# A change to a kernel

A Trainium2 kernel in raw Bass. Each change is traced through the code before it is run; then its result is given, and at the end why.

## The inputs

From the reference program:

~~~python
kernel_name = 'mk_metaformer_d1_conv_nchw512_r4_4e329b'
~~~

The reference program's inputs, by name, type and shape:

~~~text
x: float32 [4, 128, 32, 32]
L0_conv_w_scale1: float32 [32, 128, 1, 1]
L0_conv_gn1_g: float32 [32]
L0_conv_gn1_b: float32 [32]
L0_conv_w_cata: float32 [9, 32, 3, 3]
L0_conv_w_catb: float32 [9, 32, 3, 3]
L0_conv_w_catc: float32 [9, 32, 3, 3]
L0_conv_w_catd: float32 [9, 32, 3, 3]
L0_conv_w_scale2: float32 [32, 160, 1, 1]
L0_conv_gn2_g: float32 [32]
L0_conv_gn2_b: float32 [32]
L0_conv_w_scale3: float32 [128, 32, 1, 1]
L0_conv_gn3_g: float32 [128]
L0_conv_gn3_b: float32 [128]
L0_ffn_gate_w: float32 [8, 128]
L0_ffn_w1: float32 [8, 512, 128]
L0_ffn_b1: float32 [8, 512]
L0_ffn_w2: float32 [8, 128, 512]
L0_ffn_b2: float32 [8, 128]
~~~

## The kernel

This version passes the check below. Parts that the changes do not touch are left out, as marked.

~~~python
from contextlib import ExitStack
import concourse.bass as bass
import numpy as np
from concourse import mybir
from concourse.alu_op_type import AluOpType as ALU
ACT = mybir.ActivationFunctionType
F32 = mybir.dt.float32
F16 = mybir.dt.float16
I32 = mybir.dt.int32
U32 = mybir.dt.uint32
AX_X = mybir.AxisListType.X
P = 128
B, C, HH, WW = 4, 128, 32, 32
HW = HH * WW
T = B * HW
CI = 32
KK = 9
DILS = (1, 4, 8, 12)
ND = len(DILS)
PAD = max(DILS)
WP = HH + 2 * PAD
HALF = HW // 2
RH = HH // 2
PT = HW // P
TT = T // P
E, HID = 8, 512
HC = HID // P
NQ = 2 * TT
STEP = 2 * P
NJ = (2 * T + E * (STEP - 1)) // STEP
HT = TT // 2
KA = -(-(T - E * (STEP - 1)) // STEP)
QA = KA * STEP // P
LN_C_EPS, GN_EPS, LN_T_EPS = 1e-6, 1e-5, 1e-5
SX = 2.0 ** 7
SW = 2.0 ** 8
SF = 2.0 ** 12
COLS = {}
def _cols():
    at = 0
    for name, n in (("gn", 6), ("w1", CI), ("gate", E), ("wcat", KK * ND * KK), ("w2", 5 * CI),
                    ("w3", C), ("ident", P), ("avg", P), ("group", P), ("fold", 4 * KK), ("iota8", E),
                    ("count", NJ), ("row", 1)):
        COLS[name] = (at, at + n)
        at += n
    return at
NS = _cols()
WX = {"w1": (0, HID), "w2": (HID, 2 * HID), "b1": (2 * HID, 2 * HID + HC), "b2": (2 * HID + HC, 2 * HID + HC + 1)}
NWX = WX["b2"][1]
# ... lines 50 to 55 left out
    def put(name, value, rows=P):
        a, b = COLS[name]
        c32[:rows, a - base:b - base] = value
# ... lines 59 to 81 left out
def build(nc, x, small, c16, experts, out):
    ctx = ExitStack()
    with ctx:
        def sb(name, shape, dt=F32):
            return ctx.enter_context(nc.sbuf_tensor(name, shape, dt))
        def sem(name):
            return ctx.enter_context(nc.semaphore(name))
        X = sb("X", [P, T])
        prm = sb("prm", [P, NS])
        k16 = sb("k16", [P, NC16], F16)
        SCR = sb("SCR", [P, 2 * TT * C + STEP])
        RG = sb("RG", [P, P + E])
        WC1 = sb("WC1", [P, CI])
        WCS = sb("WCS", [P, 2, KK * ND * KK], F16)
        WCB = sb("WCB", [P, KK, ND, P // 2], F16)
        W2B = sb("W2B", [P, 5, P])
        MV = sb("MV", [P, 4, HW])
        MSQ, VAR, LOG = MV[:, 0, :], MV[:, 1, :], MV[:, 2:4, :]
        Z = sb("Z", [P, HW])
        RX = sb("RX", [P, 2 * WP * WP])
        XD = RX[:, 0:WP * WP].rearrange("p (h w) -> p h w", w=WP)
        XP = [RX[:, (2 + i) * WP * WP // 2:(3 + i) * WP * WP // 2].bitcast(F16).rearrange("p (h w) -> p h w", w=WP)
              for i in range(2)]
        HI = [slice(0, P // 2), slice(P // 2, P)]
        LO = HI[::-1]
        XTL = RX[:, 0:TT * (C + E)].rearrange("p (t n) -> p t n", t=TT)
        st = sb("st", [P, 2, 6])
        aff = sb("aff", [P, 16])
        FE = sb("FE", [P, 2, PT * B * KK])
        mx = sb("mx", [P, ND, PT * B])
        FHL = sb("FHL", [P, ND, PT * B * KK, 2], F16)
        FT = sb("FT", [P, ND, HW], F16)
        PRF = sb("PRF", [P, 8 * HW + STEP])
        PR = PRF[:, 0:8 * HW].rearrange("p (a n) -> p a n", a=8)
        DIRECT = MV[:, 0:2, :]
        SUM1, SUM2, RING, OWN = PR[:, 0:2, :], PR[:, 2:4, :], PR[:, 4:7, :], PR[:, 7, :]
        R3 = PR[:, 0:4, :]
        NROW = C
        XN = SCR[:, TT * C:TT * C + TT * NROW].rearrange("p (t n) -> p t n", n=NROW)
        XSQ = PR[:, 0:T // HW, :].rearrange("p a n -> p (a n)")
        Y2 = Z
        Y3_BANK = (0, 2, 6, 4)
        Y3_AGAIN = 0
        TOKEN_BANK = (5, 2, 3)
        OHN, RUN = 16, 4
        NRUN = OHN // RUN
        OHR = sb("OHR", [P, 2 * TT * P], F16)[:, :].rearrange("p (m i r n) -> p m i r n", i=NRUN, r=P, n=RUN)
        QB = NQ - QA
        OHQ_A = WCB[:, :, :, :].rearrange("p a b c -> p (a b c)")[:, 0:3 * TT * QA].rearrange(
# ... lines 131 to 133 left out
        OHQ_B = PRF[:, ohq_at:raw_at].bitcast(F16).rearrange("p (m v i q n) -> p m v i q n", v=2, i=NRUN, q=QB, n=RUN)
        def one_hot_q(buffer, m):
            if buffer is OHQ_A:
                return OHQ_A[:, m, 2, :, :, :]
            n = OHN * QB // 2
            raw = PRF[:, raw_at + m * n:raw_at + (m + 1) * n] if m < 3 else Z[:, 0:n]
            return raw.bitcast(F16).rearrange("p (i q n) -> p i q n", i=NRUN, n=RUN)
        WIDE = RX[:, TT * (C + E):2 * WP * WP].bitcast(F16)
        IOTA_R = WIDE[:, 0:P * RUN].rearrange("p (r n) -> p r n", n=RUN)
        YIN = SCR[:, 0:2 * TT * C].rearrange("p (t j c) -> p t j c", j=2, c=C)
        CMB = PR[:, 0:2, :].rearrange("p s (i n) -> p s i n", n=C)
        OUT = PR[:, 2:4, :]
# ... lines 146 to 159 left out
        NL = NJ - KA
# ... lines 161 to 167 left out
        NR = 8
        NWE = 4
        GX = RX[:, 0:NR * C].rearrange("p (r n) -> p r n", r=NR)
        YS = RX[:, NR * C:2 * NR * C].rearrange("p (r n) -> p r n", r=NR)
        WE = sb("WE", [P, NWE, NWX])
        XTA, YTA = SCR, PRF
        GF = MV[:, 2:4, :]
        GY = MV[:, 0, :].rearrange("p (s n) -> p s n", n=C)
        PS = ctx.enter_context(nc.psum_tensor("PS", [P, 8, 512], F32))
        xr = nc.dram_tensor("token_rows", [T, NROW], F32).ap()
        xra = nc.dram_tensor("first_token_rows", [T // 2, NROW], F32).ap()
        yr = nc.dram_tensor("expert_rows", [2 * T, C], F32).ap()
        def prm_(name):
            a, b = COLS[name]
            return prm[:, a:b]
        def k16_(name):
            a, b = C16[name]
            return k16[:, a:b]
        def bank(i, n=512):
            return PS[:, i, 0:n]
        def banks2(i):
            return PS[:, i:i + 2, :].rearrange("p a n -> p (a n)")
        def tap_view(t, d, k, r0=0, rows=HH):
            oy, ox = PAD + d * (k // 3 - 1) + r0, PAD + d * (k % 3 - 1)
            return t[:, oy:oy + rows, ox:ox + WW]
        def plane(v):
            return v.rearrange("p (h w) -> p h w", w=WW)
# ... lines 195 to 220 left out
        gn3v_done, gn3s_done, gn3a_done = sem("gn3v_done"), sem("gn3s_done"), sem("gn3a_done")
        r3_done, x1_done = sem("r3_done"), [sem(f"x1_done{b}") for b in range(B // 2)]
        late_sums_done = sem("late_sums_done")
        tok_done, tokc_done = sem("tok_done"), sem("tokc_done")
# ... lines 225 to 228 left out
        mask_done, rank_done = sem("mask_done"), sem("rank_done")
# ... lines 230 to 246 left out
        PLAN = ('SsDssEsss', 'SsDssEsss', 'SsDssEsss', 'SPsPsDsPE')
        NPR = ND * KK
        def of_kind(kinds, n):
            return sum(1 for m in range(n) if PLAN[m // KK][m % KK] in kinds)
        FB_BANK = (2, 3, 4)
        LOWER_FILTERS_BANK = 4
        ROWS_OF = ((0, RH + DILS[0]), (RH + DILS[0], HH))
        def product_buffer(n):
            d, kind = n // KK, PLAN[n // KK][n % KK]
            return {"S": SUM2[:, d % 2, :], "D": SUM1[:, d % 2, :], "E": OWN, "s": RING[:, of_kind("s", n) % 3, :],
                    "P": DIRECT[:, of_kind("P", n) % 2, :]}[kind]
        TOP = 3
        SOFTMAX_STEPS = (0, 1, 2, 3, 4, 6)
        FILTERS_AT = 2 * TOP + 8
        LOGITS_AT = (8, 9, 9, 10, 11, 12, 12, 13, 14)
        FIRST_FILTERS_AFTER = 5
        ACCUMULATE = []
# ... lines 264 to 273 left out
        def accumulated(d, what):
            return 2 + [a[1:] for a in ACCUMULATE].index((d, what, 1))
        NPAIR = NQ // 2
        OLAG = 1
        FIRST_OUT = 4
        FIRST_SCATTERS = 2
        ONES_AT = {2: (0,), 3: (1, 2, 3)}
        ONE_HOTS_AT = {3: (0,)}
        ONE_HOTS_EARLY_AT = {4: (1, 2, 3)}
        def complete(m):
            def with_first(k):
                if m <= k:
                    return STEP * m
                r, rest = m - k, 2 * T - STEP * k
                return STEP * m - max(min((STEP - 1) * f, STEP * r - rest // E * f) for f in range(E))
            if m >= NJ:
                return 2 * T
            return min(with_first(k) for k in range(KA, T // STEP + 1))
        LAST_WRITE = [min(m for m in range(NJ + 1) if complete(m) >= STEP * (k + 1)) for k in range(NPAIR)]
        def turned_out_by(j):
            begun = (j + 8) // 2 if j < NPAIR - 3 else (NPAIR + 4) // 2 + 3 * (j - NPAIR + 4) // 2
            return min(begun, sum(1 for m in LAST_WRITE if m <= j - OLAG))
        def turned_by(j):
            if j < 0:
                return 1
            return min(NPAIR, j + 3) if j > KA - 3 else min(KA, j + 3)
        def part(j, name):
            a, b = WX[name]
            return WE[:, j % NWE, a:b]
        def first_layer(j, c):
            at = (c % 2) * STEP
            return PS[:, 2 + 2 * (j % 2) + c // 2, at:at + STEP]
        IN, OUT_T = PS[:, 0, 0:STEP], PS[:, 1, 0:STEP]
        def second_layer(j):
            return PS[:, 6 if j < KA else 6 + j % 2, 0:STEP]
        def column(engine, j):
            return nc.values_load(ati[0:1, 1, j:j + 1], engines=(engine,), min_val=0, max_val=2 * T - 1,
                                  skip_runtime_bounds_check_because="a step begins at a slot of its expert")
        def load_outputs(engine, b, h):
            t0 = b * PT + h * PT // 2
            engine.dma_start(YIN[:, t0:t0 + PT // 2, :, :].rearrange("p t c n -> p (t c n)"),
                             yr.rearrange("(p t) n -> p (t n)", t=2 * TT)[:, 2 * t0 * C:2 * (t0 + PT // 2) * C]
                             ).then_inc(y_in[2 * b + h], 16)
        block = ctx.enter_context(nc.Block())
        @block.sync
        def _(sp):
            sp.dma_start(prm[:, :], small).then_inc(small_in, 16)
            for b in (1, 3):
                sp.dma_start(X[:, b * HW:(b + 1) * HW], x[b]).then_inc(x_in[b], 16)
            def store_rows(b):
                sp.wait_ge(xn_done, PT * (b + 1))
                if b < B // 2:
                    sp.dma_start(xra.rearrange("(p t) n -> p t n", t=HT)[:, b * PT:(b + 1) * PT, :],
                                 XN[:, b * PT:(b + 1) * PT, :]).then_inc(first_rows_out[b], 16)
                sp.dma_start(xr.rearrange("(p t) n -> p t n", t=TT)[:, b * PT:(b + 1) * PT, :],
                             XN[:, b * PT:(b + 1) * PT, :]).then_inc(rows_out[b], 16)
            def take_expert(j):
                if j == KA:
                    sp.wait_ge(steps_done, 2)
                if j >= NWE:
                    sp.wait_ge(yt_done, j - NWE + 1)
                e = nc.values_load(ati[0:1, 0, j:j + 1], engines=(mybir.EngineType.SP,), min_val=0, max_val=E - 1,
                                   skip_runtime_bounds_check_because="a count of experts passed, or an expert's number")
                sp.dma_start(WE[:, j % NWE, :], experts[:, bass.ds(e, 1), :].rearrange("p e n -> p (e n)")
                             ).then_inc(w_in[j % NWE], 16)
# ... lines 339 to 354 left out
            for b in range(B):
                for h in range(2):
                    sp.wait_ge(fin_done, 2 * b + h + 1)
                    sp.dma_start(out[b][:, h * HALF:(h + 1) * HALF],
                                 OUT[:, b % 2, h * HALF:(h + 1) * HALF]).then_inc(out_done[b], 16)
            for b in range(B):
                sp.wait_ge(out_done[b], 32)
# ... lines 362 to 375 left out
            def chain(ins):
                steps[0] += 1
                ins.then_inc(pool_step, 1)
                pool.wait_ge(pool_step, steps[0])
# ... lines 380 to 400 left out
            def gather(q):
                if q >= NR and q % 2 == 0:
                    pool.wait_ge(xt_done, (q - NR) // 2 + 1)
                    pool.sem_inc(pool_held, 1)
                nc.gpsimd.indirect_dma_start(GX[:, q % NR, :], None, xra if q < QA else xr, bass.IndirectOffsetOnAxis(
                    ap=dsti[:, 0, q:q + 1].bitcast(U32), axis=0)).then_inc(g_in[q % NR], 16)
            def scatter(q):
                if q % 2 == 0:
                    pool.wait_ge(ys_done, q // 2 + 1)
                    pool.sem_inc(pool_held, 1)
                nc.gpsimd.indirect_dma_start(yr, bass.IndirectOffsetOnAxis(ap=dsti[:, 1, q:q + 1].bitcast(U32), axis=0),
                                             YS[:, q % NR, :], None).then_inc(y_out[q % NR], 16)
# ... lines 413 to 439 left out
        def _(act):
            steps = [0]
            def inverse_std(out_, var, done):
                steps[0] += 1
                nc.scalar.activation(out_, var, ACT.Ln).then_inc(ln_done, 1)
                act.wait_ge(ln_done, steps[0])
                nc.scalar.activation(out_, out_, ACT.Exp, scale=-0.5).then_inc(done, 1)
            nc.scalar.preload_act_table_set("natural_log_exp_and_others")
            for b in (0, 2):
                act.dma_start(X[:, b * HW:(b + 1) * HW], x[b]).then_inc(x_in[b], 16)
            act.dma_start(k16[:, :], c16).then_inc(c16_in, 16)
            for b in range(B):
# ... lines 452 to 454 left out
            for h in range(2):
                act.wait_ge(mean_done, h + 1)
                nc.scalar.activation(MSQ[:, h * HALF:(h + 1) * HALF], bank(h), ACT.Square).then_inc(mean2_done, 1)
            for h in range(2):
                act.wait_ge(var_done, h + 1)
# ... lines 460 to 471 left out
            def evacuate_logits(d):
                if d >= 2:
                    act.wait_ge(tlog_done, d - 1)
                for h in range(2):
                    if d == 0 and h == 0:
                        act.wait_ge(upper_logit_done, 1)
                    else:
                        act.wait_ge(logit_done, d + 1)
                    nc.scalar.activation(LOG[:, d % 2, h * HALF:(h + 1) * HALF], PS[:, h, :],
                                         ACT.Copy, scale=1.0 / (SX * SW)).then_inc(log_done, 1)
            def exponential(d):
                act.wait_ge(fsub_done, d + 1)
                nc.scalar.activation(FE[:, d % 2, :], FE[:, d % 2, :], ACT.Exp).then_inc(fexp_done, 1)
                act.wait_ge(fn_done, d + 1)
                nc.scalar.activation(FHL[:, d, :, 0], FE[:, d % 2, :], ACT.Copy).then_inc(fhi_done, 1)
            def evacuate_filters(d):
                parts = [(ft_done, ftc_done, 5, slice(0, HW))]
                if d == 0:
                    parts = [(upper_ft_done, upper_ftc_done, 5, slice(0, HALF)),
                             (ft_done, ftc_done, LOWER_FILTERS_BANK, slice(HALF, HW))]
                for turned_, copied, b, s in parts:
                    act.wait_ge(turned_, d + 1)
                    nc.scalar.activation(FT[0:8 * KK, d, s], PS[0:8 * KK, b, :].bitcast(F16)[:, s], ACT.Copy).then_inc(copied, 1)
            for d in range(ND):
                evacuate_logits(d)
# ... lines 497 to 508 left out
            nc.scalar.activation(R3[:, 3, :], banks2(Y3_BANK[last]), ACT.Square, scale=HW ** -0.5,
                                 accum_out=mv3[:, 1, last:B]).then_inc(last_stats_done, 1)
            act.wait_ge(gn3v_done, 1)
            inverse_std(mv3[:, 5, :], mv3[:, 4, :], gn3s_done)
            act.wait_ge(gn3a_done, 1)
            def relu3(b, halves):
                if b == B - 1:
                    act.wait_ge(y3_done, 2 * B + 2)
                n = HW // halves
                y3 = banks2(Y3_AGAIN if b == B - 1 else Y3_BANK[b])
                for h in range(halves):
                    nc.scalar.activation(R3[:, b, h * n:(h + 1) * n], y3[:, h * n:(h + 1) * n], ACT.Relu,
                                         bias=mv3[:, 8, b:b + 1], scale=mv3[:, 7, b:b + 1]).then_inc(r3_done, 2 // halves)
            def evacuate_tokens(b, groups=range(PT // 2)):
                for g in (b * PT // 2 + i for i in groups):
                    act.wait_ge(tok_done, g + 1)
                    nc.scalar.activation(XTL[:, 2 * g:2 * g + 2, :].rearrange("p a n -> p (a n)"),
                                         PS[:, TOKEN_BANK[g % 3], 0:2 * (C + E)], ACT.Copy).then_inc(tokc_done, 1)
            def token_scale(b):
                act.wait_ge(tvar_done, b + 1)
                inverse_std(gw[:, 0, b * PT:(b + 1) * PT], ts[:, 1, b * PT:(b + 1) * PT], tstd_done)
            def token_norm(b, tiles=range(PT)):
                act.wait_ge(taff_done, b + 1)
                for t in (b * PT + i for i in tiles):
                    nc.scalar.activation(XN[:, t, 0:C], XTL[:, t, 0:C], ACT.Identity, bias=nb[:, t:t + 1],
                                         scale=rN[:, t:t + 1]).then_inc(xn_done, 1)
            def rows_of_ones(ready, buffer, m):
                act.wait_ge(oh_done, ready)
                nc.scalar.activation(buffer[:, m, 1, :, :, :], one_hot_q(buffer, m), ACT.Copy,
                                     scale=prm_("row")).then_inc(ohp_done, 1)
            relu3(0, 2)
            relu3(1, 2)
            evacuate_tokens(0)
            evacuate_tokens(1)
            relu3(2, 1)
            relu3(3, 1)
            evacuate_tokens(2, range(2))
            for b in range(B // 2):
                token_scale(b)
                token_norm(b)
                evacuate_tokens(2, range(2 + b, 3 + b))
            evacuate_tokens(3)
            for m in range(2):
                rows_of_ones(m + 1, OHQ_A, m)
            act.wait_ge(tvar_done, B // 2 + 1)
            inverse_std(gw[:, 0, HT:TT], ts[:, 1, HT:TT], tstd_done)
            nc.scalar.preload_act_table_set("gelu_and_others")
            def turned(k):
                act.wait_ge(xt_done, k + 1)
                nc.scalar.activation(XTA[:, k * STEP:(k + 1) * STEP], IN, ACT.Copy).then_inc(xtc_done, 1)
            def gelu(j):
                act.wait_ge(w_in[j % NWE], 16 * (j // NWE + 1))
                act.wait_ge(h_done, j + 1)
                for c in range(HC):
                    last = nc.scalar.activation(GF[:, j % 2, c * STEP:(c + 1) * STEP], first_layer(j, c),
                                                ACT.Gelu, bias=part(j, "b1")[:, c:c + 1])
                last.then_inc(gelu_done, 1)
            def finish(j):
                act.wait_ge(y_done, j + 1)
                if j == HT * P // STEP:
                    act.wait_ge(late_sums_done, 1)
                nc.scalar.activation(YTA[:, j * STEP:(j + 1) * STEP], second_layer(j), ACT.Identity,
                                     bias=part(j, "b2")).then_inc(yt_done, 1)
            def turned_out(k):
                act.wait_ge(to_done, k + 1)
                nc.scalar.activation(YS[:, 2 * k:2 * k + 2, :].rearrange("p r n -> p (r n)"), OUT_T,
                                     ACT.Copy).then_inc(ys_done, 1)
            for b in range(B // 2):
                act.wait_ge(rows_out[b], 16)
            token_norm(2)
            turned(0)
            token_norm(3)
            for j in range(NJ):
                gelu(j)
                if 1 <= j <= KA:
                    finish(j - 1)
                for k in range(min(FIRST_OUT, turned_out_by(j - 1)), min(FIRST_OUT, turned_out_by(j))):
                    turned_out(k)
                for m in ONES_AT.get(j, ()):
                    rows_of_ones(2 + m + 1, OHQ_B, m)
                for k in range(turned_by(j - 1), turned_by(j)):
                    if k == NPAIR // 2:
                        for b in range(B // 2, B):
                            act.wait_ge(rows_out[b], 16)
# ... lines 593 to 618 left out
        def _(dve):
            steps = [0]
            def chain(ins):
                steps[0] += 1
                ins.then_inc(dve_step, 1)
                dve.wait_ge(dve_step, steps[0])
# ... lines 625 to 628 left out
            dve.wait_ge(wmean_done, 1)
            nc.vector.tensor_tensor(WC1[:, :], prm_("w1"), bank(7, CI), ALU.subtract).then_inc(wc_ready, 1)
            nc.vector.tensor_tensor(RG[:, P:P + E], prm_("gate"), PS[:, 7, CI:CI + E], ALU.subtract).then_inc(wc_ready, 1)
            chain(nc.vector.tensor_scalar(WCS[:, 0, :], prm_("wcat"), SW, None, ALU.mult))
            chain(nc.vector.scalar_tensor_tensor(WCS[:, 1, :], prm_("wcat"), SW, WCS[:, 0, :], ALU.mult, ALU.subtract))
# ... lines 634 to 674 left out
            def softmax(d, step):
# ... lines 676 to 678 left out
                if step == 0:
                    dve.wait_ge(tlog_done, d + 1)
                    nc.vector.tensor_reduce(m, tl, AX_X, ALU.max).then_inc(fmax_done, 1)
                if step == 1:
                    dve.wait_ge(fmax_done, d + 1)
# ... lines 684 to 698 left out
            for n in range(NPR):
# ... lines 700 to 710 left out
                for h in range(2):
# ... lines 712 to 714 left out
                    nc.vector.tensor_tensor(plane(buffer[:, h * HALF:(h + 1) * HALF]),
                                            tap_view(XD, DILS[d], k, h * RH, RH),
                                            plane(bank(FB_BANK[(2 * n + h) % 3])), ALU.mult).then_inc(prod_done, 1)
                if kind == "E":
                    dve.wait_ge(prod_done, 2 * n + 2)
# ... lines 720 to 745 left out
            nc.vector.scalar_tensor_tensor(m[:, 4, :], m[:, 3, :], GN_EPS, m[:, 4, :], ALU.add,
                                           ALU.subtract).then_inc(gn3v_done, 1)
            dve.wait_ge(gn3s_done, 1)
            chain(nc.vector.tensor_scalar(m[:, 7, :], m[:, 5, :], gn[:, 4:5], None, ALU.mult))
            chain(nc.vector.tensor_tensor(m[:, 8, :], m[:, 7, :], m[:, 2, :], ALU.mult))
            nc.vector.tensor_scalar(m[:, 8, :], m[:, 8, :], -1.0, gn[:, 5:6], ALU.mult, ALU.add).then_inc(gn3a_done, 1)
            for b in range(2):
                for h in range(2):
                    s = slice(b * HW + h * HALF, b * HW + (h + 1) * HALF)
                    dve.wait_ge(r3_done, 2 * b + h + 1)
                    nc.vector.tensor_tensor(X[:, s], X[:, s], R3[:, b, h * HALF:(h + 1) * HALF], ALU.add).then_inc(x1_done[b], 1)
            def token_stats(b):
                for i in range(PT):
                    if i % 2 == 0:
                        dve.wait_ge(tokc_done, (b * PT + i) // 2 + 1)
                    last = nc.vector.bn_stats(st4[:, b * PT + i, :], XTL[:, b * PT + i, 0:C])
                last.then_inc(tstat_done, 1)
            token_stats(0)
            token_stats(1)
            def te(v):
                return v.rearrange("p (t e) -> p t e", e=E)
# ... lines 767 to 770 left out
            def choose(a, b):
                n = b - a
                i8 = prm_("iota8").unsqueeze(1).to_broadcast([P, n, E])
                def wide(v):
                    return v[:, a:b].unsqueeze(2).to_broadcast([P, n, E])
                def largest(L, top, first, onehot):
                    chain(nc.vector.tensor_reduce(top[:, a:b], L, AX_X, ALU.max))
                    chain(nc.vector.tensor_tensor(eq[:, a:b, :], L, wide(top), ALU.is_equal))
                    chain(nc.vector.scalar_tensor_tensor(code[:, a:b, :], eq[:, a:b, :], -float(E), i8, ALU.mult, ALU.add))
                    chain(nc.vector.tensor_reduce(first[:, a:b], code[:, a:b, :], AX_X, ALU.min))
                    chain(nc.vector.tensor_tensor(onehot[:, a:b, :], code[:, a:b, :], wide(first), ALU.is_equal))
                dve.wait_ge(tokc_done, b // 2)
                raw = XTL[:, a:b, C:C + E]
                largest(raw, gw[:, 1, :], gw[:, 6, :], oh1)
# ... lines 785 to 794 left out
            def mark(a, b):
                nc.vector.tensor_tensor(by_t(mask16[:, :])[:, a:b, :], oh1[:, a:b, :], oh2[:, a:b, :],
                                        ALU.add).then_inc(mask_done, 1)
            def place(a, b, places, view):
                for c, oh in enumerate((oh1, oh2)):
                    chain(nc.vector.tensor_tensor(code[:, a:b, :], oh[:, a:b, :], by_t(places), ALU.mult))
                    chain(nc.vector.tensor_reduce(slot[:, c * TT + a:c * TT + b], code[:, a:b, :], AX_X, ALU.add))
                chain(nc.vector.tensor_copy(view(si[:, 0, :]), view(slot[:, :])))
                chain(nc.vector.tensor_scalar(view(si[:, 1, :]), view(si[:, 0, :]), 7, None, ALU.arith_shift_right))
                chain(nc.vector.tensor_scalar(view(si[:, 2, :]), view(si[:, 0, :]), P - 1, None, ALU.bitwise_and))
                chain(nc.vector.tensor_copy(view(q16[:, :]), view(si[:, 1, :])))
                chain(nc.vector.tensor_copy(view(r16[:, :]), view(si[:, 2, :])))
            def one_hots(ready, buffer, i, m, lo, n):
                s = slice(m * OHN, (m + 1) * OHN)
                def wide(v, k):
                    return v.rearrange("p (i n) -> p i n", n=RUN).unsqueeze(2).to_broadcast([P, NRUN, k, RUN])
                def each(v, k):
                    return v.unsqueeze(1).to_broadcast([P, NRUN, k, RUN])
                nc.vector.tensor_tensor(one_hot_q(buffer, i), each(IOTA_R[:, lo:lo + n, :], n), wide(q16[:, s], n),
                                        ALU.is_equal).then_inc(oh_done, 1)
                nc.vector.tensor_tensor(OHR[:, m, :, :, :], each(IOTA_R, P), wide(r16[:, s], P), ALU.is_equal).then_inc(ohr_done, 1)
                dve.wait_ge(oh_done, ready)
                nc.vector.tensor_tensor(buffer[:, i, 0, :, :, :], one_hot_q(buffer, i), wide(k16_("place")[:, s], n),
                                        ALU.mult).then_inc(ohq_done, 1)
            def destinations(half, b, lo, n):
                dve.wait_ge(dest_done, half)
                chain(nc.vector.tensor_copy(dst[:, lo:lo + n], PS[:, b, n:2 * n]))
                chain(nc.vector.scalar_tensor_tensor(dsti[:, 0, lo:lo + n], dst[:, lo:lo + n], float(TT * half), bank(b, n),
                                                     ALU.mult, ALU.add))
                nc.vector.scalar_tensor_tensor(dsti[:, 1, lo:lo + n], dst[:, lo:lo + n], float(2 * TT), bank(b, n), ALU.mult,
                                               ALU.add).then_inc(scatter_ready, 1)
                nc.vector.tensor_scalar(dsti[:, 0, lo:lo + n], dsti[:, 0, lo:lo + n], 1, None,
                                        ALU.arith_shift_right).then_inc(gather_ready, 1)
            nc.vector.memset(zeros, 0.0).then_inc(zeros_done, 1)
            nc.vector.memset(before[:, 0:1], 0.0).then_inc(zeros_done, 1)
            choose(0, HT)
            mark(0, HT)
            dve.wait_ge(rank_done, 1)
            dve.wait_ge(zeros_done, 2)
            n = E * HT
            counted = before[:, 0:n + 1]
            chain(nc.vector.tensor_tensor_scan(counted[:, 1:], PS[:, 1, n:2 * n], zeros[:, 0:n], 0.0, ALU.add, ALU.max))
            begin, ends = by_e(counted[:, :-1])[:, :, 0], by_e(counted[:, 1:])[:, :, HT - 1]
            places = sl[:, 0:n]
            chain(nc.vector.tensor_tensor(size, ends, begin, ALU.subtract))
# ... lines 840 to 844 left out
            chain(nc.vector.scalar_tensor_tensor(base, upto, float(STEP), limit, ALU.mult, ALU.subtract))
            chain(nc.vector.tensor_tensor(edge, begin, limit, ALU.add))
            chain(nc.vector.tensor_tensor(shift, base, begin, ALU.subtract))
            chain(nc.vector.tensor_tensor(places, counted[:, :-1], PS[:, 1, 0:n], ALU.add))
            chain(nc.vector.tensor_tensor(by_e(over[:, 0:n]), by_e(places), edge.unsqueeze(2).to_broadcast([P, E, HT]), ALU.is_ge))
            chain(nc.vector.scalar_tensor_tensor(places, over[:, 0:n], float(4 * T), places, ALU.mult, ALU.add))
            chain(nc.vector.tensor_tensor(by_e(places), by_e(places), shift.unsqueeze(2).to_broadcast([P, E, HT]), ALU.add))
# ... lines 852 to 857 left out
                                          upto.unsqueeze(1).to_broadcast([P, KA, E]), ALU.is_gt))
            chain(nc.vector.tensor_reduce(at[:, 1, 0:KA], passed, AX_X, ALU.add))
            nc.vector.tensor_copy(ati[:, 0, 0:KA], at[:, 1, 0:KA]).then_inc(first_steps_done, 1)
            destinations(1, 4, 0, QA)
            token_stats(2)
            token_stats(3)
            s = slice(HT, TT)
# ... lines 865 to 877 left out
            nc.vector.tensor_tensor(gw[:, 2, :], gw[:, 2, :], rN, ALU.mult).then_inc(gscale_done, 1)
            dve.wait_ge(rank_done, 2)
            n = E * TT
            chain(nc.vector.tensor_tensor_scan(before[:, 1:], PS[:, 7, n:2 * n], zeros, 0.0, ALU.add, ALU.max))
# ... lines 882 to 929 left out
            nc.vector.scalar_tensor_tensor(ati[:, 1, KA:NJ], step, float(STEP), at[:, 2, KA:NJ], ALU.mult,
                                           ALU.add).then_inc(steps_done, 1)
            dve.wait_ge(tok_done, B * PT // 2)
            for b in range(B // 2, B):
                s = slice(b * HW, (b + 1) * HW)
                nc.vector.tensor_tensor(X[:, s], X[:, s], R3[:, b, :], ALU.add).then_inc(late_sums_done, 1)
            dve.wait_ge(late_sums_done, 2)
            def finish(j):
                dve.wait_ge(w_in[j % NWE], 16 * (j // NWE + 1))
                dve.wait_ge(y_done, j + 1)
                if j >= 1:
                    dve.wait_ge(yt_done, j)
                s = column(mybir.EngineType.DVE, j)
                nc.vector.tensor_scalar(YTA[:, bass.ds(s, STEP)], second_layer(j), part(j, "b2"), None,
                                        ALU.add).then_inc(yt_done, 1)
            def turned_out(k):
                s = 2 * k % NR
                dve.wait_ge(to_done, k + 1)
                if 2 * k >= NR:
                    for r in (s, s + 1):
                        dve.wait_ge(y_out[r], 16 * (2 * k // NR))
                nc.vector.tensor_copy(YS[:, s:s + 2, :].rearrange("p r n -> p (r n)"), OUT_T).then_inc(ys_done, 1)
# ... lines 952 to 991 left out
        def _(pe):
# ... lines 993 to 995 left out
            def per_image(first_bank, lhs, rhs, done, wait=None):
                for h in range(2):
                    for b in range(B):
                        if wait:
                            wait(b)
                        last = nc.tensor.matmul(PS[b * CI:(b + 1) * CI, first_bank + h, :], lhs,
                                                rhs[:, b * HW + h * HALF:b * HW + (h + 1) * HALF], start=True, stop=True)
                    last.then_inc(done, 1)
# ... lines 1004 to 1006 left out
            per_image(2, WC1[:, :], X, u_done)
            def keep_busy(n, b):
                for _ in range(n):
                    nc.tensor.matmul(bank(b), k16_("ident"), k16_("sel")[:, 0:HALF], start=True, stop=True)
            def logits(d, tap):
                if tap == 0 and d >= 1:
                    pe.wait_ge(log_done, 2 * d)
                for h in range(2):
                    for i, t in enumerate(XP):
                        last = nc.tensor.matmul(PS[i * (P // 2):(i + 1) * (P // 2), h, :], WCB[:, tap, d, :],
                                                tap_view(t, DILS[d], tap, h * RH, RH), start=(tap == 0), stop=(tap == KK - 1))
                if tap == KK - 1:
                    last.then_inc(logit_done, 1)
            def turn_logits(d, i):
                if i % (PT // 2) == 0:
                    pe.wait_ge(log_done, 2 * d + 1 + (i > 0))
                    if d >= 1:
                        pe.wait_ge(ftc_done, d)
                last = nc.tensor.matmul(PS[:, 5, i * B * KK:(i + 1) * B * KK], LOG[:, d % 2, i * P:(i + 1) * P],
                                        prm_("fold"), start=True, stop=True)
                if i == PT - 1:
                    last.then_inc(tlog_done, 1)
            def turn_filters(d):
                pe.wait_ge(fhl_done, d + 1)
                w = 2 * B * KK
                for i in range(PT):
                    b = LOWER_FILTERS_BANK if d == 0 and i >= PT // 2 else 5
                    last = nc.tensor.transpose(PS[0:w, b, i * (P // 2):(i + 1) * (P // 2)].bitcast(F16),
                                               FHL[:, d, :, :].rearrange("p a b -> p (a b)")[:, i * w:(i + 1) * w],
                                               k16_("ident"))
                    if d == 0 and i == PT // 2 - 1:
                        last.then_inc(upper_ft_done, 1)
                last.then_inc(ft_done, 1)
            def spread(g):
                n, h = g // 2, g % 2
                d, k = n // KK, n % KK
                if k == 0 and d == 0:
                    pe.wait_ge(ftc_done if h else upper_ftc_done, 1)
                elif k == 0 and h == 0:
                    pe.wait_ge(ftc_done, d + 1)
                if g >= 3:
                    pe.wait_ge(prod_done, g - 2)
                nc.tensor.matmul(bank(FB_BANK[g % 3]), k16_("sel")[0:8 * KK, k * P:(k + 1) * P],
                                 FT[0:8 * KK, d, h * HALF:(h + 1) * HALF], start=True, stop=True).then_inc(fb_done, 1)
            def accumulate(d, what, h):
                if what == "S":
                    pe.wait_ge(ring_used, of_kind("s", (d + 1) * KK))
                    source = SUM2[:, d % 2, :]
                elif what == "D":
                    pe.wait_ge(own_used, d + 1)
                    source = SUM1[:, d % 2, :]
                else:
                    pe.wait_ge(prod_done, 2 * what + h + 1)
                    source = product_buffer(what)
                nc.tensor.matmul(bank(6 + h), W2B[:, 1 + d, :], source[:, h * HALF:(h + 1) * HALF], start=False,
                                 stop=(d, what, h) == [a[1:] for a in ACCUMULATE if a[3] == h][-1]).then_inc(acc_done, 1)
# ... lines 1063 to 1065 left out
            for h in range(2):
                for tap in range(KK):
                    for i, t in enumerate(XP):
                        if tap == 0:
                            pe.wait_ge(xl_done, 2 * h + i + 1)
                        last = nc.tensor.matmul(PS[i * (P // 2):(i + 1) * (P // 2), h, :], WCB[:, tap, 0, :],
                                                tap_view(t, DILS[0], tap, h * RH, RH), start=(tap == 0), stop=(tap == KK - 1))
                last.then_inc(logit_done if h else upper_logit_done, 1)
            for i in range(PT):
                turn_logits(0, i)
# ... lines 1076 to 1100 left out
            def third_conv(b, h, first):
                rows = slice(b * CI, (b + 1) * CI)
                nc.tensor.matmul(bank(first + h), prm_("w3")[rows, :], Y2[rows, h * HALF:(h + 1) * HALF],
                                 start=True, stop=True).then_inc(y3_done, 1)
            def tokens(b, groups=range(PT // 2)):
                for g in (b * PT // 2 + i for i in groups):
                    if b < B // 2:
                        pe.wait_ge(x1_done[b], 1 if g % (PT // 2) < PT // 4 else 2)
                    else:
                        pe.wait_ge(r3_done, 2 * (b + 1))
                    if g == 1:
                        pe.wait_ge(r3_done, 4)
                    if g >= 3:
                        pe.wait_ge(tokc_done, g - 2)
                    for i in range(2):
                        t = 2 * g + i
                        to = PS[:, TOKEN_BANK[g % 3], i * (C + E):(i + 1) * (C + E)]
                        last = nc.tensor.matmul(to, X[:, t * P:(t + 1) * P], RG[:, :], start=True, stop=(b < B // 2))
                        if b >= B // 2:
                            last = nc.tensor.matmul(to, R3[:, b, t % PT * P:(t % PT + 1) * P], RG[:, :], start=False, stop=True)
                    last.then_inc(tok_done, 1)
            pe.wait_ge(prod_done, 2 * NPR)
            for h in range(2):
# ... lines 1124 to 1127 left out
            keep_busy(3, 5)
            pe.wait_ge(gs_done, 1)
            nc.tensor.matmul(bank(4, 2 * B), prm_("group"), mv3[:, 0:2, :], start=True, stop=True).then_inc(gm_done, 1)
            keep_busy(6, 5)
            tokens(0)
            tokens(1)
            pe.wait_ge(r3_done, 2)
            for h in range(2):
                third_conv(B - 1, h, Y3_AGAIN)
            def first_ranks():
                half = mask16[:, :].rearrange("p (e t) -> p e t", e=E)[:, :, 0:HT]
                pe.wait_ge(mask_done, 1)
                nc.tensor.matmul(bank(1, E * HT), k16_("before"), half, start=True, stop=True)
                nc.tensor.matmul(PS[:, 1, E * HT:2 * E * HT], k16_("ones"), half, start=True, stop=True).then_inc(rank_done, 1)
            tokens(2, range(3))
            pe.wait_ge(r3_done, 2 * B)
            first_ranks()
            tokens(2, range(3, PT // 2))
            tokens(3)
            def one_hot(ready, buffer, i, m, out_, first, last_):
                for done in (ohp_done, ohr_done, ohq_done):
                    pe.wait_ge(done, ready)
                for n in range(OHN):
                    last = nc.tensor.matmul(out_, OHR[:, m, n // RUN, :, n % RUN], buffer[:, i, 0:2, n // RUN, :, n % RUN],
                                            start=(first and n == 0), stop=(last_ and n == OHN - 1))
                if last_:
                    last.then_inc(dest_done, 1)
            for i in range(2):
                one_hot(i + 1, OHQ_A, i, 2 * i, bank(4, 2 * QA), i == 0, i == 1)
            keep_busy(12, 7)
            def ranks():
                pe.wait_ge(mask_done, 2)
                nc.tensor.matmul(bank(7, E * TT), k16_("before"), mask16[:, :], start=True, stop=True)
                nc.tensor.matmul(PS[:, 7, E * TT:2 * E * TT], k16_("ones"), mask16[:, :], start=True, stop=True).then_inc(rank_done, 1)
            def turn_in(k):
                if k >= 1:
                    pe.wait_ge(xtc_done, k)
                for i in range(2):
                    q = 2 * k + i
                    pe.wait_ge(g_in[q % NR], 16 * (q // NR + 1))
                    last = nc.tensor.transpose(IN[:, i * P:(i + 1) * P], GX[:, q % NR, :], prm_("ident"))
                last.then_inc(xt_done, 1)
            def hidden(j):
                pe.wait_ge(w_in[j % NWE], 16 * (j // NWE + 1))
                pe.wait_ge(xtc_done, min(j + 1, NPAIR))
                if j < KA:
                    columns = XTA[:, j * STEP:(j + 1) * STEP]
                else:
                    columns = XTA[:, bass.ds(column(mybir.EngineType.PE, j), STEP)]
                for c in range(HC):
                    last = nc.tensor.matmul(first_layer(j, c), part(j, "w1")[:, c * P:(c + 1) * P], columns,
                                            start=True, stop=True)
                last.then_inc(h_done, 1)
            def output(j):
                pe.wait_ge(gelu_done, j + 1)
                if j == KA:
                    pe.wait_ge(scatter_ready, 2)
                if j >= 1:
                    pe.wait_ge(yt_done, j if j < KA else j - 1)
                for c in range(HC):
                    last = nc.tensor.matmul(second_layer(j), part(j, "w2")[:, c * C:(c + 1) * C],
                                            GF[:, j % 2, c * STEP:(c + 1) * STEP], start=(c == 0), stop=(c == HC - 1))
                last.then_inc(y_done, 1)
            def turn_out(k):
                pe.wait_ge(yt_done, LAST_WRITE[k])
                if k >= 1:
                    pe.wait_ge(ys_done, k)
                for i in range(2):
                    q = 2 * k + i
                    last = nc.tensor.transpose(OUT_T[:, i * P:(i + 1) * P], YTA[:, q * P:(q + 1) * P], prm_("ident"))
                last.then_inc(to_done, 1)
            pe.wait_ge(pad_done, 1)
            pe.wait_ge(scatter_ready, 1)
            turn_in(0)
            for j in range(NJ + OLAG):
                if j == KA:
                    pe.wait_ge(steps_done, 2)
                if j == 0:
                    ranks()
                if j < NJ:
                    hidden(j)
                for m in ONE_HOTS_EARLY_AT.get(j, ()):
                    one_hot(2 + m + 1, OHQ_B, m, m, bank(7, 2 * QB), m == 0, m == 3)
                out = range(turned_out_by(j - 1), turned_out_by(j))
                for k in out[:-1]:
# ... lines 1213 to 1235 left out
def kernel(**inputs):
# ... lines 1237 to 1239 left out
    rep = lambda v: np.tile(v, (B, 1))
    col = lambda v, n: np.tile(v.reshape(-1, 1), (n, 1))
# ... lines 1242 to 1261 left out
    aps = {k: nc.dram_tensor(k, v.shape, mybir.dt.from_np(v.dtype), kind="ExternalInput").ap() for k, v in arrays.items()}
    out = nc.dram_tensor("out", [B, C, HW], F32, kind="ExternalOutput").ap()
# ... lines 1264 to 1267 left out
~~~

## The check

Each version is built for the chip and then run in the instruction-level simulator with its race detector on. The run must end, and the outputs must be finite and agree with the reference within bounds. A version can fail by a data race, a semaphore race, a deadlock, NaN or inf, wrong values, a read of memory that it has not written, or a refusal by the build. The simulator fills memory that was never written with NaN and refuses most reads of bytes that still belong to an earlier tile.

## Change 1, to the kernel above

~~~diff
--- before.py
+++ after.py
@@ -121,8 +121,9 @@
         XSQ = PR[:, 0:T // HW, :].rearrange("p a n -> p (a n)")
         Y2 = Z
         Y3_BANK = (0, 2, 6, 4)
-        Y3_AGAIN = 0
-        TOKEN_BANK = (5, 2, 3)
+        Y3_AGAIN = 2
+        TOKEN_BANK = (5, 4, 0, 1)
+        AHEAD = 2
         OHN, RUN = 16, 4
         NRUN = OHN // RUN
         OHR = sb("OHR", [P, 2 * TT * P], F16)[:, :].rearrange("p (m i r n) -> p m i r n", i=NRUN, r=P, n=RUN)
@@ -277,9 +278,9 @@
         OLAG = 1
         FIRST_OUT = 4
         FIRST_SCATTERS = 2
-        ONES_AT = {2: (0,), 3: (1, 2, 3)}
-        ONE_HOTS_AT = {3: (0,)}
-        ONE_HOTS_EARLY_AT = {4: (1, 2, 3)}
+        ONES_AT = {3: (0, 1), 4: (2, 3)}
+        ONE_HOTS_EARLY_AT = {4: (0, 1)}
+        ONE_HOTS_AT = {4: (2, 3)}
         def complete(m):
             def with_first(k):
                 if m <= k:
@@ -541,15 +542,17 @@
             evacuate_tokens(0)
             evacuate_tokens(1)
             relu3(2, 1)
+            token_scale(0)
+            token_norm(0)
+            evacuate_tokens(2, range(2))
             relu3(3, 1)
-            evacuate_tokens(2, range(2))
-            for b in range(B // 2):
-                token_scale(b)
-                token_norm(b)
-                evacuate_tokens(2, range(2 + b, 3 + b))
-            evacuate_tokens(3)
+            token_scale(1)
+            evacuate_tokens(2, range(2, 3))
+            token_norm(1)
             for m in range(2):
                 rows_of_ones(m + 1, OHQ_A, m)
+            evacuate_tokens(2, range(3, PT // 2))
+            evacuate_tokens(3)
             act.wait_ge(tvar_done, B // 2 + 1)
             inverse_std(gw[:, 0, HT:TT], ts[:, 1, HT:TT], tstd_done)
             nc.scalar.preload_act_table_set("gelu_and_others")
@@ -575,18 +578,22 @@
                                      ACT.Copy).then_inc(ys_done, 1)
             for b in range(B // 2):
                 act.wait_ge(rows_out[b], 16)
-            token_norm(2)
             turned(0)
-            token_norm(3)
+            token_norm(2, range(PT // 2))
             for j in range(NJ):
+                if j == 0:
+                    for k in range(turned_by(-1), turned_by(0)):
+                        turned(k)
                 gelu(j)
+                if j < 3:
+                    token_norm(2 + (j + 1) // 2, range((j + 1) % 2 * PT // 2, ((j + 1) % 2 + 1) * PT // 2))
                 if 1 <= j <= KA:
                     finish(j - 1)
                 for k in range(min(FIRST_OUT, turned_out_by(j - 1)), min(FIRST_OUT, turned_out_by(j))):
                     turned_out(k)
                 for m in ONES_AT.get(j, ()):
                     rows_of_ones(2 + m + 1, OHQ_B, m)
-                for k in range(turned_by(j - 1), turned_by(j)):
+                for k in range(turned_by(j - 1), turned_by(j) if j else 1):
                     if k == NPAIR // 2:
                         for b in range(B // 2, B):
                             act.wait_ge(rows_out[b], 16)
@@ -749,11 +756,12 @@
             chain(nc.vector.tensor_scalar(m[:, 7, :], m[:, 5, :], gn[:, 4:5], None, ALU.mult))
             chain(nc.vector.tensor_tensor(m[:, 8, :], m[:, 7, :], m[:, 2, :], ALU.mult))
             nc.vector.tensor_scalar(m[:, 8, :], m[:, 8, :], -1.0, gn[:, 5:6], ALU.mult, ALU.add).then_inc(gn3a_done, 1)
-            for b in range(2):
-                for h in range(2):
-                    s = slice(b * HW + h * HALF, b * HW + (h + 1) * HALF)
-                    dve.wait_ge(r3_done, 2 * b + h + 1)
-                    nc.vector.tensor_tensor(X[:, s], X[:, s], R3[:, b, h * HALF:(h + 1) * HALF], ALU.add).then_inc(x1_done[b], 1)
+            for b, h in ((0, 1), (1, 0), (1, 1), (0, 0)):
+                s = slice(b * HW + h * HALF, b * HW + (h + 1) * HALF)
+                dve.wait_ge(r3_done, 2 * b + h + 1)
+                if (b, h) == (0, 0):
+                    dve.wait_ge(tok_done, AHEAD)
+                nc.vector.tensor_tensor(X[:, s], X[:, s], R3[:, b, h * HALF:(h + 1) * HALF], ALU.add).then_inc(x1_done[b], 1)
             def token_stats(b):
                 for i in range(PT):
                     if i % 2 == 0:
@@ -833,7 +841,7 @@
             dve.wait_ge(zeros_done, 2)
             n = E * HT
             counted = before[:, 0:n + 1]
-            chain(nc.vector.tensor_tensor_scan(counted[:, 1:], PS[:, 1, n:2 * n], zeros[:, 0:n], 0.0, ALU.add, ALU.max))
+            chain(nc.vector.tensor_tensor_scan(counted[:, 1:], PS[:, 6, n:2 * n], zeros[:, 0:n], 0.0, ALU.add, ALU.max))
             begin, ends = by_e(counted[:, :-1])[:, :, 0], by_e(counted[:, 1:])[:, :, HT - 1]
             places = sl[:, 0:n]
             chain(nc.vector.tensor_tensor(size, ends, begin, ALU.subtract))
@@ -845,7 +853,7 @@
             chain(nc.vector.scalar_tensor_tensor(base, upto, float(STEP), limit, ALU.mult, ALU.subtract))
             chain(nc.vector.tensor_tensor(edge, begin, limit, ALU.add))
             chain(nc.vector.tensor_tensor(shift, base, begin, ALU.subtract))
-            chain(nc.vector.tensor_tensor(places, counted[:, :-1], PS[:, 1, 0:n], ALU.add))
+            chain(nc.vector.tensor_tensor(places, counted[:, :-1], PS[:, 6, 0:n], ALU.add))
             chain(nc.vector.tensor_tensor(by_e(over[:, 0:n]), by_e(places), edge.unsqueeze(2).to_broadcast([P, E, HT]), ALU.is_ge))
             chain(nc.vector.scalar_tensor_tensor(places, over[:, 0:n], float(4 * T), places, ALU.mult, ALU.add))
             chain(nc.vector.tensor_tensor(by_e(places), by_e(places), shift.unsqueeze(2).to_broadcast([P, E, HT]), ALU.add))
@@ -858,7 +866,7 @@
                                           upto.unsqueeze(1).to_broadcast([P, KA, E]), ALU.is_gt))
             chain(nc.vector.tensor_reduce(at[:, 1, 0:KA], passed, AX_X, ALU.add))
             nc.vector.tensor_copy(ati[:, 0, 0:KA], at[:, 1, 0:KA]).then_inc(first_steps_done, 1)
-            destinations(1, 4, 0, QA)
+            destinations(1, 7, 0, QA)
             token_stats(2)
             token_stats(3)
             s = slice(HT, TT)
@@ -1102,22 +1110,31 @@
                 rows = slice(b * CI, (b + 1) * CI)
                 nc.tensor.matmul(bank(first + h), prm_("w3")[rows, :], Y2[rows, h * HALF:(h + 1) * HALF],
                                  start=True, stop=True).then_inc(y3_done, 1)
+            def token_bank(g, i):
+                return PS[:, TOKEN_BANK[g % 4], i * (C + E):(i + 1) * (C + E)]
+            def tokens_of_input(g, stop):
+                for i in range(2):
+                    last = nc.tensor.matmul(token_bank(g, i), X[:, (2 * g + i) * P:(2 * g + i + 1) * P], RG[:, :],
+                                            start=(stop or i == 0), stop=stop)
+                return last
             def tokens(b, groups=range(PT // 2)):
                 for g in (b * PT // 2 + i for i in groups):
-                    if b < B // 2:
-                        pe.wait_ge(x1_done[b], 1 if g % (PT // 2) < PT // 4 else 2)
+                    summed = AHEAD <= g < HT // 2
+                    if summed:
+                        pe.wait_ge(x1_done[b], 1 if b == 0 or g % (PT // 2) < PT // 4 else 2)
                     else:
-                        pe.wait_ge(r3_done, 2 * (b + 1))
-                    if g == 1:
-                        pe.wait_ge(r3_done, 4)
-                    if g >= 3:
-                        pe.wait_ge(tokc_done, g - 2)
-                    for i in range(2):
-                        t = 2 * g + i
-                        to = PS[:, TOKEN_BANK[g % 3], i * (C + E):(i + 1) * (C + E)]
-                        last = nc.tensor.matmul(to, X[:, t * P:(t + 1) * P], RG[:, :], start=True, stop=(b < B // 2))
-                        if b >= B // 2:
-                            last = nc.tensor.matmul(to, R3[:, b, t % PT * P:(t % PT + 1) * P], RG[:, :], start=False, stop=True)
+                        pe.wait_ge(r3_done, 1 if g < AHEAD else 2 * (b + 1))
+                    if g == AHEAD:
+                        pe.wait_ge(r3_done, 2)
+                    if g >= 4:
+                        pe.wait_ge(tokc_done, g - 3)
+                    if g >= AHEAD:
+                        last = tokens_of_input(g, summed)
+                    if not summed:
+                        for i in range(2):
+                            t = (2 * g + i) % PT
+                            last = nc.tensor.matmul(token_bank(g, i), R3[:, b, t * P:(t + 1) * P], RG[:, :],
+                                                    start=False, stop=(i == 1))
                     last.then_inc(tok_done, 1)
             pe.wait_ge(prod_done, 2 * NPR)
             for h in range(2):
@@ -1128,22 +1145,24 @@
             keep_busy(3, 5)
             pe.wait_ge(gs_done, 1)
             nc.tensor.matmul(bank(4, 2 * B), prm_("group"), mv3[:, 0:2, :], start=True, stop=True).then_inc(gm_done, 1)
-            keep_busy(6, 5)
+            keep_busy(4, 5)
+            tokens_of_input(0, False)
+            pe.wait_ge(gn3v_done, 1)
+            tokens_of_input(1, False)
             tokens(0)
             tokens(1)
-            pe.wait_ge(r3_done, 2)
+            pe.wait_ge(r3_done, 4)
             for h in range(2):
                 third_conv(B - 1, h, Y3_AGAIN)
             def first_ranks():
                 half = mask16[:, :].rearrange("p (e t) -> p e t", e=E)[:, :, 0:HT]
                 pe.wait_ge(mask_done, 1)
-                nc.tensor.matmul(bank(1, E * HT), k16_("before"), half, start=True, stop=True)
-                nc.tensor.matmul(PS[:, 1, E * HT:2 * E * HT], k16_("ones"), half, start=True, stop=True).then_inc(rank_done, 1)
+                nc.tensor.matmul(bank(6, E * HT), k16_("before"), half, start=True, stop=True)
+                nc.tensor.matmul(PS[:, 6, E * HT:2 * E * HT], k16_("ones"), half, start=True, stop=True).then_inc(rank_done, 1)
             tokens(2, range(3))
-            pe.wait_ge(r3_done, 2 * B)
             first_ranks()
             tokens(2, range(3, PT // 2))
-            tokens(3)
+            tokens(3, range(2))
             def one_hot(ready, buffer, i, m, out_, first, last_):
                 for done in (ohp_done, ohr_done, ohq_done):
                     pe.wait_ge(done, ready)
@@ -1153,8 +1172,9 @@
                 if last_:
                     last.then_inc(dest_done, 1)
             for i in range(2):
-                one_hot(i + 1, OHQ_A, i, 2 * i, bank(4, 2 * QA), i == 0, i == 1)
-            keep_busy(12, 7)
+                one_hot(i + 1, OHQ_A, i, 2 * i, bank(7, 2 * QA), i == 0, i == 1)
+            tokens(3, range(2, PT // 2))
+            keep_busy(6, 6)
             def ranks():
                 pe.wait_ge(mask_done, 2)
                 nc.tensor.matmul(bank(7, E * TT), k16_("before"), mask16[:, :], start=True, stop=True)
@@ -1198,14 +1218,15 @@
                 last.then_inc(to_done, 1)
             pe.wait_ge(pad_done, 1)
             pe.wait_ge(scatter_ready, 1)
+            pe.wait_ge(tokc_done, B * PT // 2)
             turn_in(0)
             for j in range(NJ + OLAG):
                 if j == KA:
                     pe.wait_ge(steps_done, 2)
-                if j == 0:
-                    ranks()
                 if j < NJ:
                     hidden(j)
+                if j == 1:
+                    ranks()
                 for m in ONE_HOTS_EARLY_AT.get(j, ()):
                     one_hot(2 + m + 1, OHQ_B, m, m, bank(7, 2 * QB), m == 0, m == 3)
                 out = range(turned_out_by(j - 1), turned_out_by(j))
~~~

### Trace

1. The diff, in order.
- Banks: `Y3_AGAIN` 0→2. `TOKEN_BANK` becomes (5, 4, 0, 1). `AHEAD = 2` is new.
- `ONES_AT`, `ONE_HOTS_EARLY_AT` and `ONE_HOTS_AT` are redistributed over steps 3 and 4.
- ACT: `token_scale`/`token_norm`, `evacuate_tokens` and `relu3(3, 1)` are reordered. The norms of images 2 and 3 are cut up around `gelu(0..2)`. Two `turned` calls go before `gelu(0)`.
- DVE: the `X += R3` halves are reordered, with a `tok_done` wait on (0,0). First ranks are read in bank 6, first destinations in bank 7.
- PE: token groups 0 and 1 start from raw X and add R3. Groups rotate over four banks. First ranks use bank 6 and first one-hots bank 7.
- PE: `tokens(3)` is split, `keep_busy` changes, a `tokc_done` wait is added, and `ranks()` moves from j=0 to after `hidden(1)`.

2. Constants: PT=8, TT=32, HT=16, STEP=256, KA=ceil(2056/256)=9, QA=18, QB=46, NPAIR=32, NJ=39. There are 16 token groups.

3. PSUM bits for groups 0 and 1. `tokens_of_input(0, False)` gives i=0 `start=True` and i=1 `start=False`, in columns 0:136 and 136:272 of bank 5. Does i=1 add onto `keep_busy` data? The Trainium skill (PSUM page) says that `first_mm` clears the bits of the whole 2 KiB bank, so i=1 overwrites. The R3 matmuls with `start=False` then add on both column ranges. Had i=1 used start, it would have cleared the bits of i=0, which `start=(stop or i == 0)` avoids. Groups 8 to 15 follow the same form. Groups 2 to 7 use `start=True, stop=True` with nothing added afterwards, so cleared bits do no harm.

4. Bank ownership at the start. Group 1 uses bank 4, which holds the `group` matmul result that DVE reads. `pe.wait_ge(gn3v_done, 1)` precedes it, and no printed DVE line after that increment reads bank 4. Group 2 uses bank 0 and group 3 bank 1, both read by `relu3(0, 2)`. `if g == AHEAD: pe.wait_ge(r3_done, 2)` covers both halves.

5. `third_conv(B - 1, h, 2)` writes banks 2 and 3, which `relu3(1, 2)` reads. r3_done counts 1,2 for image 0, 3,4 for image 1, 6 for image 2 and 8 for image 3. The new wait is 4, so both reads have ended. `relu3(3)` waits `y3_done` 10 and reads banks 2 and 3. `hidden(0)` reuses them after `tokens(3)` has waited `r3_done` 8.

6. X and R3 for groups 0 and 1. R3 tiles 0..3 lie in the first half of image 0, and `r3_done` 1 is exactly that half. Could DVE overwrite X tiles 0..3 under PE? (0,0) waits `tok_done` 2, which follows both groups. Groups 2 and 3 read tiles 4..7, and the first `x1_done[0]` increment comes from (0,1), those very columns. Groups 4 and 5 need x1_done[1]=1, from (1,0); groups 6 and 7 need 2. All increments of one semaphore come from DVE in order. There is no cycle, since groups 0 and 1 need only ACT's first relu.

7. No PE wait names the second increment of x1_done[0] any more. Is the (0,0) write left loose? It is followed on DVE by `token_stats`, whose `tstat_done` comes later. The Trainium skill calls the VectorE queue strict FIFO, so later DVE increments cover it. No PE token matmul reads those columns again.

8. Bank rotation: `g >= 4` waits `tokc_done` g-3. g=4 waits 1 (group 0 out of bank 5), g=9 waits 6 (group 5 out of bank 4), g=15 waits 12 (group 11 out of bank 1). Each is the previous owner.

9. ACT/PE cycle check. ACT: evacuate 0..7, relu 2, norm 0, evacuate 8,9, relu 3, evacuate 10, norm 1, two ones, evacuate 11, 12..15. PE: groups 8,9,10 need tokc 5,6,7; ranks; group 11 needs 8; groups 12,13 need 9,10; one-hots need the ones; groups 14,15 need 11,12. Ones need evacuation only through group 10. DVE's `rank_done` 1 needs PE only through group 10. No printed edge closes a circle. `token_variance` is partly left out; its printed input for images 0 and 1 is `tstat_done`, reached with tokc 8.

10. Bank 6 for first ranks: its last reader is `relu3(2)`, and `tokens(2)` waited `r3_done` 6. The removed wait on 2*B protected bank 1 from relu 3, which now reads banks 2 and 3. DVE reads `PS[:, 6, ...]` in the scan and in `places`, both chained before `one_hots`. `keep_busy(6, 6)` follows waits of 2 on `ohq_done`, so the reads are over. No `PS[:, 1` or bank 4 read of ranks remains printed.

11. Bank 7 for first one-hots: `destinations(1, 7, 0, QA)` matches. `ranks()` rewrites bank 7 after `scatter_ready` 1, attached to the last DVE instruction reading that bank. `output(0..8)` uses bank 6; bank 7 returns as a second layer at j=9, after `scatter_ready` 2.

12. `turn_in(0)` writes bank 0, and `hidden(1)` banks 4 and 5. The new `tokc_done` 16 wait frees 0, 1, 4 and 5 together.

13. Split norms. Before gelu(0): image 2, range(4). j=0: image 2+1//2=2, range(4,8). j=1: image 3, range(0,4). j=2: image 3+0, range(4,8). All 16 tiles occur once, in `xn_done` order. XTL tiles 24..31 sit at columns 3264..4351 of RX; GX and YS end at 2048 and WIDE starts at 4352. XN is overwritten only from `turned(16)`, behind `rows_out`. Identity is filler in every table set.

14. SP consequence: `store_rows(3)` now needs `xn_done` 32, which follows gelu(2) and so `w_in[2]`. If experts 1 and 2 were issued after that store, a hang would follow. The SP order is left out. The four WE slots need no `yt_done` for experts 0..3, so nothing printed forces them behind the store.

15. Early `turned(1)`, `turned(2)`: turned_by(-1)=1, turned_by(0)=3. At j=0 the later loop is range(1, 1), so nothing doubles. PE's turn-ins are in left-out lines. `hidden(1)` needs xtc 2, so `turn_in(1)` precedes it; `turn_in(2)` needs only xtc 2 and a gather, not a gelu.

16. `ranks()` later: `gelu(0)` is no longer behind `mask_done` 2. It writes MV[:, 2:4]. Could `choose(HT, TT)` scratch lie there? `code`, `before` and `zeros` are used after `rank_done` 2 as well, beyond the old ordering, so they cannot have relied on it. The place of `eq` is left out.

17. One-hots at step 4. m=0,1 need ACT's ones from j=3, behind `finish(2)`. m=2,3 need ones at j=4, behind `finish(3)` and so `output(3)`. That output belongs to PE iteration 4 with OLAG=1. The EARLY loop is printed before the outputs; the other loop is left out, and its name places it later. Order 0,1,2,3 keeps start on m=0 and stop on m=3 in bank 7.

18. Weighing: every printed bank handover and count closes. The riskiest new access is group 1 in bank 4 plus the delayed X half, closed by `gn3v_done` 1 and `tok_done` AHEAD. What remains is unseen order on SP and PE, where a hang would be the failure. The forecast is a pass.

Verdict before the run: it passes the check (chance of passing: 79 in 100).

### Result

The version failed with a data race.

~~~text
PsumBankConflict: PSUM bank conflict (core 0): Activation READ(PS) and the earlier PE WRITE(PS) both use PSUM bank 5, partitions 0-31, and nothing orders them: the earlier instruction is PE instruction #401 and engine Activation is only synchronized with PE instructions through #399.
Prior Instruction I-3435 :  PE Matmult out=[dt.float32@PS_set+2696:[[4096, 128], [1, 136]]] in=[dt.float32@RG_set:[[136, 128], [1, 136]], dt.float32@X_set+1152:[[4096, 128], [1, 128]]] start_tensor_calc=True stop_tensor_calc=True tile_size=(128, 128) tile_position=(0, 0)  update:S[tok_done]++1
Current Instruction I-1215 : ACT Activation wait:S[tok_done]>=4 out=[dt.float32@RX_set+816:[[6272, 128], [1, 272]]] in=[dt.float32@PS_set+2560:[[4096, 128], [1, 272]], 0, 1, 0] func=ActivationFunctionType.Copy  update:S[tokc_done]++1
~~~

## Trying a fix

The message sets an ACT read of bank 5 (2560 = 5 * 512), waiting `tok_done` 4 and writing RX column 816 = 6 * 136, against PE's write at 2696 in bank 5. That read is `evacuate_tokens` for g=3. The write reads X from 1152, tile 9, so it belongs to group 4. PE puts group 3 in `TOKEN_BANK[3 % 4]`, bank 1, and group 4 in bank 5. The change gave `TOKEN_BANK` four entries and PE `g % 4`, but ACT kept `TOKEN_BANK[g % 3]`, so it takes group 3 from bank 5. PE's `tokc_done` 1 wait for group 4 covers only group 0's evacuation. ACT must follow PE's rotation; returning PE to three banks would undo the change. `evacuate_tokens` is the only printed leftover; `FB_BANK` still has three entries.

~~~diff
--- before.py
+++ after.py
@@ -525,5 +525,5 @@
                     act.wait_ge(tok_done, g + 1)
                     nc.scalar.activation(XTL[:, 2 * g:2 * g + 2, :].rearrange("p a n -> p (a n)"),
-                                         PS[:, TOKEN_BANK[g % 3], 0:2 * (C + E)], ACT.Copy).then_inc(tokc_done, 1)
+                                         PS[:, TOKEN_BANK[g % 4], 0:2 * (C + E)], ACT.Copy).then_inc(tokc_done, 1)
             def token_scale(b):
                 act.wait_ge(tvar_done, b + 1)
~~~

With `g % 4` on both engines, group 3 is read from bank 1 after `tok_done` 4, and group 4 reuses bank 5 after `tokc_done` 1, its last reader. Groups 5 to 15 close in the same way. No count or space total changes. The run stopped early, so a fault in the later reordering of norms, ranks or one-hots may still be hidden, above all in left-out SP, Pool and PE lines. A pass is more likely. Chance of passing: 80 in 100.

The patched version passed the check.

The run confirms that the index cures the fault; the patched version was not run on a chip. The patch keeps four banks, `AHEAD` and the whole reordering, and adds no wait. It gives up nothing, and no other printed use of `TOKEN_BANK` needs mending. The faults that the forecast feared in left-out SP, Pool and PE lines did not show in the simulator. The pass does not test each hunk of the change alone.

## Why change 1 failed

The deciding rule is in the message: a TensorE write and a ScalarE read in one bank and quadrant, with nothing that orders them, are a `PsumBankConflict`; the Trainium skill's PSUM page says that on the chip the two at once raise `PSUM_COLLISION`. Before the change both engines rotated over three banks with `g % 3`, and PE's wait for `tokc_done` `g - 2` covered the last reader of the bank it was about to write.

A chip would be harmed too. Whatever the timing, group 3 would be fetched from bank 5 instead of bank 1, so the tokens are wrong; a chip was not run.

The trace in hindsight. Step 8 went wrong: "g=4 waits 1 (group 0 out of bank 5), g=9 waits 6 (group 5 out of bank 4), g=15 waits 12 (group 11 out of bank 1)". It took PE's index for both engines and never quoted the consumer, which no hunk of the diff touches. Evaluating the printed ACT line gives bank 5 for group 0, as the step says, but bank 0 for groups 5 and 11.

Step 12 holds as ordering, since at a `tokc_done` count of 16 ACT has made all its token reads; but in the failing version none of them is a read of bank 1, so the count does not show that each group's data left its own bank. Step 18's "every printed bank handover and count closes" is false. Step 3's accumulation reasoning is not contradicted by the message. The hang possibilities in steps 14 and 17 were left open; the patched version, which differs only in the evacuation index, ended without one.

To carry over. When a bank rotation changes length, search the unchanged code for every use of the table, and compute producer bank and consumer bank for the first group past the old length. A semaphore count protects a bank only if reaching it shows that every earlier access of that bank by the other engine has ended; the counted instruction may be the last such access or one that is ordered after it.
